# Gated cross-attention followed by a quantised gated feed-forward block

A Trainium2 kernel in raw Bass, and a series of changes to it. Each change is traced through the code, then its result is given.

The kernel carves one SBUF arena into overlapping byte ranges with `view` and uses eight PSUM banks as scratch. Five hand-written engine programs share it: the tensor engine transposes and multiplies, the vector and scalar engines evacuate PSUM and normalise, Pool reduces over partitions, and SP moves data. A prologue prepares the context keys and values and quantises, transposes and stores the gate weights; attention then runs over 8 chunks of 4 tiles in a skewed software pipeline, followed by the feed-forward passes. One-off results are ordered by the running counts `steps`, `asteps` and `psteps`, and repeated ones by event semaphores awaited at `at(n)`, which is offset by `LEAD` so that waits on items before the first can pass. DMAs count 16 per transfer, in most cases on a semaphore kept for each slot.

## The inputs

The reference program's inputs, by name, type and shape:

~~~text
x: float32 [2, 2048, 512]
ctx_1024: float32 [2, 128, 512]
mask_BxS2_bk0: bool [2, 128]
g_xattn: float32 [1]
g_ffn: float32 [1]
L0_xattn_rms_scale: float32 [512]
L0_xattn_q_w: float32 [4, 512, 128]
L0_xattn_kv_w: float32 [2, 1, 512, 128]
L0_xattn_out_w: float32 [4, 128, 512]
L0_ffn_w_gate: float32 [1536, 512]
L0_ffn_w_up: float32 [1536, 512]
L0_ffn_w_down: float32 [512, 1536]
~~~

## The kernel

This version passes the check below. Parts that the changes do not touch are left out, as marked.

~~~python
import concourse.bass as bass
from concourse import mybir
from contextlib import ExitStack
P = 128
BATCH, SEQ, D = 2, 2048, 512
CTX, NH, HD = 128, 4, 128
FF = 1536
BLOCK = 32
KD = D // P
OT = FF // P
TILES = BATCH * SEQ // P
CHUNK = 512
TPC = CHUNK // P
CHUNKS = TILES // TPC
PAIR = 2 * CHUNK
UPC = OT // 2
UNITS = CHUNKS * UPC
QMAX = 32767.0
QMAX4 = 7.0
TINY = 1e-12
MASK_FILL = -2.3819763e38
LEAD = 8
KB = 1024
def at(n):
    return n + 1 + LEAD
def flamingo_kernel(nc, x, ctx_in, mask, g_xattn, g_ffn, rms_scale, q_w, kv_w, out_w, w_gate, w_up, w_down,
# ... lines 27 to 29 left out
    ALU, ACT, AX = mybir.AluOpType, mybir.ActivationFunctionType, mybir.AxisListType
    SIZE = {F32: 4, F16: 2, I16: 2, U16: 2, I32: 4, U8: 1}
    h_dram = nc.dram_tensor("h_scratch", (CHUNKS, P, TPC, D), F32, kind="Internal").ap()
    g_dram = nc.dram_tensor("gate_scratch", (UNITS, P, PAIR), F32, kind="Internal").ap()
    u_dram = nc.dram_tensor("up_scratch", (UNITS, P, PAIR), F32, kind="Internal").ap()
    wg_dram = nc.dram_tensor("w_gate_parts", (OT, P, 2, KD, P), F16, kind="Internal").ap()
    wu_dram = nc.dram_tensor("w_up_parts", (OT, P, 2, KD, P), F16, kind="Internal").ap()
    wd_dram = nc.dram_tensor("w_down_parts", (3, KD, P, 2, KD, P), F16, kind="Internal").ap()
    es = ExitStack()
    with es:
        arena = es.enter_context(nc.sbuf_tensor("arena", [P, 207 * KB // 4], F32))
        banks = [es.enter_context(nc.psum_tensor(f"bank{i}", [P, 512], F32)) for i in range(8)]
        def sem(name):
            return es.enter_context(nc.semaphore(name))
        def view(at_byte, shape, dt):
            n = SIZE[dt]
            for s in shape:
                n *= s
            assert at_byte % 4 == 0 and n % 4 == 0 and at_byte + n <= 207 * KB, (at_byte, shape)
            v = arena[:, at_byte // 4:(at_byte + n) // 4]
            if dt != F32:
                v = v.bitcast(dt)
            if len(shape) > 1:
                names = "abcde"[:len(shape)]
                v = v.rearrange(f"p ({' '.join(names)}) -> p {' '.join(names)}",
                                **{c: s for c, s in zip(names[1:], shape[1:])})
            return v
        H = view(0, [TILES, D], F32)
# ... lines 58 to 90 left out
        gg_acc, gg_run = small([2 * UPC]), small([2 * UPC])
        p_acc, p_peak = small([2]), small([UNITS])
        WRAW = view(144 * KB, [OT, D], F32)
        W_HI = view(88 * KB, [2, 3, D], F16)
        W_QI = view(94 * KB, [2, 3, D], I16)
        W_LO = view(94 * KB, [2, 3, D], F16)
        W_T = view(100 * KB, [2, 2, KD, P], F16)
        V_RAW = view(184 * KB, [3, D], F32)
        V_QI = view(190 * KB, [3, D], I16)
        V_LO = view(190 * KB, [3, D], F16)
        V_HI = view(193 * KB, [3, D], F16)
        V_T = view(196 * KB, [3, 2, KD, P], F16)
        M_RAW = view(152 * KB, [2, 2, D], F32)
        M_SUM = view(194 * KB, [2, M_GROUPS * 2], F32)
        STATS = 64 * KB
        BN_X = view(STATS, [TILES, 6], F32)
        BN_H = view(STATS + 768, [TILES, 6], F32)
# ... lines 108 to 110 left out
        W_BMAX, W_RECIP, W_BSCALE = (view(STATS + 4672 + 768 * i, [OT, D // BLOCK], F32) for i in range(3))
        RK = view(STATS + 6976, [2, HD // 2], F32)
        QC = view(72 * KB, [2, NH, CHUNK], F32)
        QS = view(88 * KB, [2, NH, CHUNK], F32)
        XN = view(104 * KB, [TPC, D], F32)
        VWP = view(112 * KB, [BATCH, 2, NH, D], F16)
        QWP = view(128 * KB, [2, KD, NH, HD], F16)
        XTC = view(136 * KB, [2, 2, KD, CHUNK], F16)
        QJUNK = view(112 * KB, [KD, NH, HD], F32)
        VJUNK = view(112 * KB, [BATCH, NH, D], F32)
        VW = view(72 * KB, [BATCH, NH, D], F32)
        SC = view(160 * KB, [2, NH, CTX], F32)
        EX = view(164 * KB, [2, NH, CTX], F32)
        PT = view(168 * KB, [2, 2, NH, P], F16)
        QW = view(172 * KB, [KD, NH, HD], F32)
        KT1 = view(180 * KB, [BATCH, CTX], F32)
        KT2 = view(181 * KB, [BATCH, CTX], F32)
        KVW = view(182 * KB, [2, KD, HD], F32)
        OW = view(186 * KB, [NH, D], F32)
        TAB = view(186 * KB, [2, 2, CHUNK], F32)
        CX = view(194 * KB, [BATCH, D], F32)
        CXT = view(198 * KB, [KD, CTX], F32)
        VT = view(200 * KB, [BATCH, CTX], F32)
        KN = view(201 * KB, [BATCH, CTX], F32)
        KR = view(202 * KB, [BATCH, HD], F32)
        KR2 = view(198 * KB, [BATCH, HD], F32)
        KM = view(199 * KB, [2, BATCH, HD // 2], F32)
        MB = view(203 * KB, [BATCH, CTX], F32)
        a0 = STATS + 1536 + 2560 + 64
        MU8 = view(a0, [BATCH, CTX], U8)
        RMS = view(a0 + 256, [KD], F32)
        st_c = [view(a0 + 288 + 8 * i, [BATCH], F32) for i in range(6)]
        NMX = view(a0 + 352, [2, NH], F32)
        RSUM = view(a0 + 384, [2, NH], F32)
        RINV = view(a0 + 416, [2, NH], F32)
# ... lines 146 to 149 left out
        XT = view(72 * KB, [CHUNKS, 2, KD, CHUNK], F16)
        G = view(0, [UNITS, PAIR], I16)
        W = view(136 * KB, [OT, 2, KD, P], F16)
        STG = view(160 * KB, [3, 2, CHUNK], F32)
        XI = view(172 * KB, [TPC, D], I16)
        XH = view(176 * KB, [TPC, D], F16)
        XL = view(180 * KB, [TPC, D], F16)
        GB = view(172 * KB, [6, PAIR], F32)
        SQ = view(196 * KB, [2, PAIR], U16)
        GQ = view(200 * KB, [2, PAIR], I16)
        LU = view(96 * KB, [UPC, PAIR], F32)
        UR = view(172 * KB, [6, PAIR], F32)
        UA = view(196 * KB, [3, PAIR], I16)
        AB = view(128 * KB, [3, PAIR], I16)
        OH = view(96 * KB, [2, OT, CHUNK], F16)
        OL = view(120 * KB, [2, OT, CHUNK], F16)
        WD = view(144 * KB, [3, KD, 2, KD, P], F16)
        UB = view(168 * KB, [3, PAIR], F32)
        HB = view(180 * KB, [2, TPC, D], F32)
        UI = view(196 * KB, [2, PAIR], I16)
        OI = view(200 * KB, [2, PAIR], I16)
        def col(v, n):
            return v[:, bass.ds(n, 1)]
        bank16 = [b[:, :].bitcast(F16).rearrange("p (a k c) -> p a k c", a=2, k=KD) for b in banks]
        bank4 = [b[:, :].rearrange("p (a c) -> p a c", a=4) for b in banks]
        TB, QB, LB, PB, OB = (0, 1), (2, 3), (4, 5), 6, 7
        XB, WB = 6, 7
        MM = 6
# ... lines 178 to 181 left out
        ld_tab = [sem(f"ld_tab{i}") for i in range(2)]
        ld_wu = [sem(f"ld_wu{i}") for i in range(3)]
        ld_gb = [sem(f"ld_gb{i}") for i in range(6)]
        ld_ur = [sem(f"ld_ur{i}") for i in range(6)]
        ld_ub = [sem(f"ld_ub{i}") for i in range(3)]
        ld_hb = [sem(f"ld_hb{i}") for i in range(2)]
        st_w = [sem(f"st_w{i}") for i in range(2)]
        st_wt = [sem(f"st_wt{i}") for i in range(3)]
        st_h, st_lu = sem("st_h"), sem("st_lu")
        st_stg = [sem(f"st_stg{i}") for i in range(3)]
        st_out = [sem(f"st_out{i}") for i in range(2)]
        idents = sem("idents")
        steps = sem("vector_steps")
# ... lines 195 to 199 left out
        def event(name):
            counted[name] = sem(name)
            return counted[name]
# ... lines 203 to 228 left out
        def ahead(j, i, d):
            if isinstance(j, int) and 8 * j + i + d >= TILES:
                return None
            e, tt = divmod(i + d, TPC)
            return j * 2 + e, e % 2, tt, (j + e // 2) // 2
        @block.vector
        def _(dve):
# ... lines 236 to 239 left out
            def step(ins, mark=None):
                n_steps[0] += 1
                ins.then_inc(steps, 1)
                dve.wait_ge(steps, n_steps[0])
                if mark:
                    marks[mark] = n_steps[0]
            def rsqrt(y, a, root, t, mark, act_step):
                marks[mark] = n_steps[0]
                dve.wait_ge(asteps, act_step)
                step(nc.vector.reciprocal(y, root))
                step(nc.vector.tensor_tensor(t, y, y, ALU.mult))
                step(nc.vector.tensor_tensor(t, t, a, ALU.mult))
                step(nc.vector.tensor_scalar(t, t, -0.5, 1.5, ALU.mult, ALU.add))
                step(nc.vector.tensor_tensor(y, y, t, ALU.mult))
# ... lines 254 to 261 left out
            def scale_of(s, inv, peak, qmax):
                step(nc.vector.tensor_scalar(s, peak, 1.0 / qmax, TINY, ALU.mult, ALU.max))
                step(nc.vector.reciprocal(inv, s))
            def power_scale(peak, power, scale, undo):
                step(nc.vector.tensor_scalar(power, peak, 1e-30, None, ALU.max))
                step(nc.vector.tensor_scalar(power.bitcast(I32), power.bitcast(I32), 0x7F800000, None,
                                             ALU.bitwise_and))
                step(nc.vector.reciprocal(scale, power))
                step(nc.vector.tensor_scalar(scale, scale, 16384.0, None, ALU.mult))
                step(nc.vector.tensor_scalar(undo, power, 1.0 / 16384.0, None, ALU.mult))
            def by_block(v):
                return v.rearrange("p s (b e) -> p (s b) e", e=BLOCK)
            def over_block(v):
                return v.rearrange("p s b -> p (s b)").unsqueeze(2).broadcast_to([P, 3 * D // BLOCK, BLOCK])
            def quantise_weights(g, raw, ints, recip, scale, slots):
                dve.wait_ge(wtrans, at((g - slots) * 3 + 2))
                nc.vector.tensor_tensor(by_block(ints), by_block(raw), over_block(recip), ALU.mult).then_inc(wq_ready, 1)
                dve.wait_ge(wq_ready, at(g))
                nc.vector.tensor_tensor(by_block(raw), by_block(ints), over_block(scale), ALU.mult).then_inc(ws_ready, 1)
            def weights_low(g, raw, low, high):
                dve.wait_ge(ws_ready, at(g))
                dve.wait_ge(whi_ready, at(g))
                nc.vector.tensor_tensor(low, raw, high, ALU.subtract).then_inc(wlo_ready, 1)
            def quantise_gate(g):
                w = slice(3 * g, 3 * g + 3)
                quantise_weights(g, WRAW[:, w], W_QI[:, g % 2], W_RECIP[:, w], W_BSCALE[:, w], 2)
            def gate_low(g):
                weights_low(g, WRAW[:, 3 * g:3 * g + 3], W_LO[:, g % 2], W_HI[:, g % 2])
            dve.wait_ge(ld_ctx, 16 * N_CTX)
# ... lines 291 to 316 left out
            HH = HD // 2
            kcos, ksin = (RK[:, i].unsqueeze(1).broadcast_to([P, BATCH, HH]) for i in range(2))
            k1, k2 = KN[:, :, 0:HH], KN[:, :, HH:]
            r1, r2 = KR[:, :, 0:HH], KR[:, :, HH:]
            dve.wait_ge(asteps, AS["knvt1"])
            step(nc.vector.tensor_tensor(r1, k1, kcos, ALU.mult))
            step(nc.vector.tensor_tensor(KM[:, 0], k2, ksin, ALU.mult))
            step(nc.vector.tensor_tensor(r1, r1, KM[:, 0], ALU.subtract))
            step(nc.vector.tensor_tensor(r2, k2, kcos, ALU.mult))
            step(nc.vector.tensor_tensor(KM[:, 1], k1, ksin, ALU.mult))
            step(nc.vector.tensor_tensor(r2, r2, KM[:, 1], ALU.add))
            step(nc.vector.tensor_copy(KR2[:, :, 0:HH], r2))
            step(nc.vector.tensor_scalar(KR2[:, :, HH:], r1, -1.0, None, ALU.mult), "kr")
            dve.wait_ge(peaks, PK["w_gate"])
            power_scale(w_all[:, 0:1], w_pow[:, 0:1], w_scale[:, 0:1], w_undo[:, 0:1])
            step(nc.vector.tensor_scalar(W_BSCALE, W_BSCALE, w_scale[:, 0:1], None, ALU.mult))
            quantise_gate(0)
            quantise_gate(1)
            dve.wait_ge(asteps, AS["vsum1"])
            step(nc.vector.tensor_reduce(v_row[:, 1:2], v_sum, axis=AX.X, op=ALU.max), "vw_row")
            gate_low(0)
            gate_low(1)
            quantise_gate(2)
            quantise_gate(3)
            dve.wait_ge(peaks, PK["vw"])
            power_scale(v_all[:, 1:2], v_pow[:, 1:2], v_scale[:, 1:2], v_undo[:, 1:2])
            marks["vw_scale"] = n_steps[0]
            dve.wait_ge(asteps, AS["tanh"])
            step(nc.vector.tensor_scalar(o_gate, v_undo[:, 1:2], gates[:, 0:1], 1.0 / PROB_SCALE, ALU.mult,
                                         ALU.mult))
            gate_low(2)
            gate_low(3)
            def x_moments(first, end):
                for n in range(first, end):
                    if n % TPC == 0:
                        dve.wait_ge(ld_x[n // TPC], 16)
                    n_steps[0] += 1
                    nc.vector.bn_stats(BN_X[:, n, :], H[:, n, :]).then_inc(steps, 1)
            def x_norms(part, first, end):
                t = slice(first, end)
                a, root, y, z, mean, var, fac = (v[:, t] for v in (ra, rb, rc, rd, mean_x, var_x, r_x))
                dve.wait_ge(steps, n_steps[0])
                moments(BN_X[:, t], mean, var, a, root)
                step(nc.vector.tensor_scalar(a, var, 1e-5, None, ALU.add))
                rsqrt(y, a, root, z, f"var_x{part}", AS[f"root_var_x{part}"])
                step(nc.vector.tensor_tensor(a, y, y, ALU.mult))
                step(nc.vector.tensor_tensor(a, a, var, ALU.mult))
                step(nc.vector.tensor_scalar(a, a, 1e-6, None, ALU.add))
                rsqrt(fac, a, root, z, f"ms_x{part}", AS[f"root_ms_x{part}"])
                step(nc.vector.tensor_tensor(fac, fac, y, ALU.mult))
                step(nc.vector.scalar_tensor_tensor(nmr_x[:, t], mean, -1.0, fac, ALU.mult, ALU.mult), f"r_x{part}")
            x_moments(0, X_FIRST)
            x_norms(0, 0, X_FIRST)
            def xt_low(c, par, tt):
                n = c * TPC + tt
                dve.wait_ge(xtc_hi, at(n))
                part = XTC[:, par, :, :, tt * P:(tt + 1) * P]
                nc.vector.scalar_tensor_tensor(part[:, 1], bank4[TB[tt % 2]], XN_SCALE, part[:, 0], ALU.mult,
                                               ALU.subtract).then_inc(xtc_lo, 1)
            def mask_and_max(c, tt, b):
                m, s = c * TPC + tt, tt % 2
                dve.wait_ge(scores_ready, at(m))
                dve.wait_ge(exp_ready, at(m - 2))
                nc.vector.tensor_tensor(SC[:, s], bank4[LB[s]],
                                        MB[:, b, :].unsqueeze(1).broadcast_to([P, NH, CTX]),
                                        ALU.add).then_inc(masked, 1)
                dve.wait_ge(masked, at(m))
                nc.vector.tensor_reduce(NMX[:, s, :], SC[:, s], axis=AX.X, op=ALU.max,
                                        negate=True).then_inc(max_ready, 1)
            def normalise(c, tt):
                m, s = c * TPC + tt, tt % 2
                dve.wait_ge(exp_ready, at(m))
                nc.vector.reciprocal(RINV[:, s, :], RSUM[:, s, :]).then_inc(inv_ready, 1)
                dve.wait_ge(inv_ready, at(m))
                nc.vector.tensor_tensor(EX[:, s], EX[:, s], RINV[:, s, :].unsqueeze(2).broadcast_to([P, NH, CTX]),
                                        ALU.mult).then_inc(probs_ready, 1)
            def probs_low(c, tt):
                m, s = c * TPC + tt, tt % 2
                dve.wait_ge(pt_hi, at(m))
                nc.vector.scalar_tensor_tensor(PT[:, s, 1], bank4[PB], PROB_SCALE, PT[:, s, 0], ALU.mult,
                                               ALU.subtract).then_inc(pt_lo, 1)
            def rope(c, par, n, turn):
                q = c * NH + n
                dve.wait_ge(q_ready, at(q))
                if n == 0:
                    dve.wait_ge(ld_tab[par], (turn + 1) * 16)
                    dve.wait_ge(scores_ready, at(c * TPC - TPC - 1))
                for buf, k in ((QC, 0), (QS, 1)):
                    last = nc.vector.scalar_tensor_tensor(buf[:, par, n, :], banks[QB[n % 2]][:, :], q_undo,
                                                          TAB[:, par, k, :], ALU.mult, ALU.mult)
                last.then_inc(roped, 1)
            def residual(c, tt):
                m = c * TPC + tt
                dve.wait_ge(attn_ready, at(m))
                nc.vector.scalar_tensor_tensor(H[:, m, :], banks[OB][:, :], o_gate, H[:, m, :],
                                               ALU.mult, ALU.add).then_inc(h_ready, 1)
            def statistics(c, tt):
                m = c * TPC + tt
                dve.wait_ge(h_ready, at(m))
                nc.vector.bn_stats(BN_H[:, m, :], H[:, m, :])
                nc.vector.tensor_reduce(col(hmax, m), H[:, m, :], axis=AX.X, op=ALU.max)
                nc.vector.tensor_reduce(col(hmin, m), H[:, m, :], axis=AX.X, op=ALU.min).then_inc(h_stats, 1)
            def slot(j, i):
                c, par, tt, b = ahead(j, i, 0)
                nxt, row, head = ahead(j, i, 1), ahead(j, i, ROW_AHEAD), ahead(j, i, HEAD_AHEAD)
                if nxt:
                    mask_and_max(nxt[0], nxt[2], nxt[3])
                probs_low(c, tt)
                if row:
                    xt_low(*row[:3])
                if nxt:
                    normalise(nxt[0], nxt[2])
                if head:
                    rope(*head[:3], j + (i + HEAD_AHEAD) // (2 * NH))
                residual(c, tt)
                statistics(c, tt)
            for tt in range(TPC):
                xt_low(0, 0, tt)
            x_moments(X_FIRST, X_FIRST + 6)
            for i in range(2):
                dve.wait_ge(st_w[i], 16 * OT // 2)
            dve.wait_ge(gsteps, 3)
            for n in range(NH):
                rope(0, 0, n, 0)
                x_moments(X_FIRST + 6 + 2 * n, X_FIRST + 8 + 2 * n)
            for tt in range(TPC):
                xt_low(1, 1, tt)
            x_moments(X_FIRST + 14, TILES)
            x_norms(1, X_FIRST, TILES)
            rope(1, 1, 0, 0)
            xt_low(2, 0, 0)
            mask_and_max(0, 0, 0)
            normalise(0, 0)
            with dve.Fori(0, CHUNKS // 2 - 2) as j:
                for i in range(2 * TPC):
                    slot(j, i)
            for j in (CHUNKS // 2 - 2, CHUNKS // 2 - 1):
                for i in range(2 * TPC):
# ... lines 455 to 497 left out
            def block_scales(c, m):
# ... lines 499 to 502 left out
                dve.wait_ge(wb_ready, at(c * 4))
                nc.vector.tensor_scalar(scale, bmax, 1.0 / QMAX4, TINY, ALU.mult, ALU.max).then_inc(wb_ready, 1)
                dve.wait_ge(wb_ready, at(c * 4 + 1))
                nc.vector.reciprocal(recip, scale).then_inc(wb_ready, 1)
                dve.wait_ge(wb_ready, at(c * 4 + 2))
                nc.vector.tensor_scalar(scale, scale, w_scale[:, m:m + 1], None, ALU.mult).then_inc(wb_ready, 1)
                dve.wait_ge(wb_ready, at(c * 4 + 3))
            def gate_chunk(c, m, rows):
# ... lines 511 to 648 left out
        def _(act):
# ... lines 650 to 653 left out
            def step(ins, name):
                n_steps[0] += 1
                assert AS[name] == n_steps[0], name
                ins.then_inc(asteps, 1)
            def root_of(mark, name, out_, in_):
                act.wait_ge(steps, marks[mark])
                step(nc.scalar.activation(out_, in_, ACT.Sqrt), name)
            def weights_high(g, raw, high, slots):
                act.wait_ge(ws_ready, at(g))
                act.wait_ge(wtrans, at((g - slots) * 3 + 2))
                nc.scalar.activation(high, raw, ACT.Copy).then_inc(whi_ready, 1)
            act.wait_ge(ld_ctx, 16 * N_CTX)
            step(nc.scalar.activation(gates, gates, ACT.Tanh), "tanh")
            root_of("ms_c", "root_c", st_c[4], st_c[3])
            act.wait_ge(steps, marks["rms"])
            for k in range(KD):
                last = nc.scalar.activation(KVW[:, :, k], KVW[:, :, k], ACT.Copy, scale=RMS[:, k:k + 1])
            step(last, "kvw")
            def take_cxt(b):
                act.wait_ge(psteps, PS[f"cxt{b}"] if b == 0 else max(PS["cxt1"], PS["kv0"]))
                step(nc.scalar.activation(CXT, bank4[b], ACT.Copy), f"cxt{b}")
            def take_kv(b):
                act.wait_ge(psteps, PS[f"kv{b}"])
                nc.scalar.activation(KN[:, b], banks[CTX_KB[b]][:, 0:CTX], ACT.Copy)
                step(nc.scalar.activation(VT[:, b], banks[CTX_VB[b]][:, 0:CTX], ACT.Copy), f"knvt{b}")
# ... lines 679 to 684 left out
            take_cxt(1)
            act.wait_ge(asteps, AS["qw"])
            step(nc.scalar.activation(QJUNK, QW, ACT.Abs, accum_out=v_row[:, 0:1]), "qsum")
            take_kv(1)
            act.wait_ge(steps, marks["qw_scale"])
            step(nc.scalar.activation(QW, QW, ACT.Copy, scale=v_scale[:, 0:1]), "qws")
            act.wait_ge(asteps, AS["qws"])
            step(nc.scalar.activation(QWP[:, 0], QW, ACT.Copy), "qwh")
            for b in range(BATCH):
# ... lines 694 to 697 left out
                for n in range(NH):
                    act.wait_ge(psteps, PS[f"vw{b}{n}"])
                    step(nc.scalar.activation(VW[:, b, n, :], banks[VWB[b][n]][:, :], ACT.Copy), f"vw{b}{n}")
                weights_high(b, WRAW[:, 3 * b:3 * b + 3], W_HI[:, b], 2)
            for b in range(BATCH):
                act.wait_ge(asteps, AS[f"vw{b}{NH - 1}"])
                step(nc.scalar.activation(VJUNK[:, b], VW[:, b], ACT.Abs, accum_out=v_sum[:, b:b + 1]), f"vsum{b}")
            for g in range(4):
                for n in range(3 * g, 3 * g + 3):
                    act.wait_ge(wtrans, at(n))
                    if n >= 2:
                        act.wait_ge(st_w[n % 2], 16 * (n // 2))
                    nc.scalar.activation(W_T[:, n % 2], bank16[4 + n % 2], ACT.Copy).then_inc(wt_ready, 1)
                if g < 2:
                    weights_high(g + 2, WRAW[:, 3 * g + 6:3 * g + 9], W_HI[:, g % 2], 2)
            act.wait_ge(steps, marks["vw_scale"])
            for b in range(BATCH):
                step(nc.scalar.activation(VW[:, b], VW[:, b], ACT.Copy, scale=v_scale[:, 1:2]), f"vws{b}")
                act.wait_ge(asteps, AS[f"vws{b}"])
                step(nc.scalar.activation(VWP[:, b, 0], VW[:, b], ACT.Copy), f"vwh{b}")
            x_parts = (slice(0, X_FIRST), slice(X_FIRST, TILES))
            root_of("var_x0", "root_var_x0", rb[:, x_parts[0]], ra[:, x_parts[0]])
            root_of("ms_x0", "root_ms_x0", rb[:, x_parts[0]], ra[:, x_parts[0]])
            def norm_tile(c, tt):
                n = c * TPC + tt
                act.wait_ge(xn_trans, at(n - TPC))
                nc.scalar.activation(XN[:, tt, :], H[:, n, :], ACT.Identity, bias=col(nmr_x, n),
                                     scale=col(r_x, n)).then_inc(xn_ready, 1)
            def take_xt(c, par, tt):
                n = c * TPC + tt
                act.wait_ge(xn_trans, at(n))
                act.wait_ge(q_ready, at(c * NH - NH - 1))
                nc.scalar.activation(XTC[:, par, 0, :, tt * P:(tt + 1) * P], bank4[TB[tt % 2]], ACT.Copy,
                                     scale=XN_SCALE).then_inc(xtc_hi, 1)
            def exps(c, tt):
                m, s = c * TPC + tt, tt % 2
                act.wait_ge(max_ready, at(m))
                act.wait_ge(probs_trans, at(m - 2))
                for n in range(NH):
                    last = nc.scalar.activation(EX[:, s, n, :], SC[:, s, n, :], ACT.Exp, bias=NMX[:, s, n:n + 1],
                                                accum_out=RSUM[:, s, n:n + 1])
                last.then_inc(exp_ready, 1)
            def take_pt(c, tt):
                m, s = c * TPC + tt, tt % 2
                act.wait_ge(probs_trans, at(m))
                act.wait_ge(attn_ready, at(m - 2))
                nc.scalar.activation(PT[:, s, 0], bank4[PB], ACT.Copy, scale=PROB_SCALE).then_inc(pt_hi, 1)
            act.wait_ge(steps, marks["r_x0"])
            for tt in range(TPC):
                norm_tile(0, tt)
            for tt in range(TPC):
                take_xt(0, 0, tt)
                norm_tile(1, tt)
            for tt in range(TPC):
                take_xt(1, 1, tt)
            norm_tile(2, 0)
            take_xt(2, 0, 0)
            norm_tile(2, 1)
            root_of("var_x1", "root_var_x1", rb[:, x_parts[1]], ra[:, x_parts[1]])
            root_of("ms_x1", "root_ms_x1", rb[:, x_parts[1]], ra[:, x_parts[1]])
            act.wait_ge(steps, marks["r_x1"])
            exps(0, 0)
            def slot(j, i):
                c, par, tt, b = ahead(j, i, 0)
                nxt, row, norm = ahead(j, i, 1), ahead(j, i, ROW_AHEAD), ahead(j, i, ROW_AHEAD + 1)
                take_pt(c, tt)
                if row:
                    take_xt(*row[:3])
                if nxt:
                    exps(nxt[0], nxt[2])
                if norm:
                    norm_tile(norm[0], norm[2])
                if not isinstance(j, int) or j < M_GROUPS // 2:
                    g, (m, half) = j * 2 + i // 4, divmod(i % 4, 2)
                    if i % 4 == 0:
                        act.wait_ge(ld_peak, (g + 1) * 32)
                    piece = M_RAW[:, m, half]
                    nc.scalar.activation(piece, piece, ACT.Abs,
                                         accum_out=col(M_SUM[:, m], g * 2 + half)).then_inc(w_summed, 1)
            with act.Fori(0, CHUNKS // 2 - 2) as j:
                for i in range(2 * TPC):
# ... lines 779 to 783 left out
            def take_x(n, c, tt, bank=XB):
                act.wait_ge(x_trans, at(n))
                nc.scalar.activation(XT[:, c, :, :, tt * P:(tt + 1) * P], bank16[bank],
                                     ACT.Copy).then_inc(xt_ready, 1)
            def take_v(c, s):
                act.wait_ge(wtrans, at((c + 4) * 3 + s))
                act.wait_ge(st_wt[s], (c + 1) * 16)
                nc.scalar.activation(V_T[:, s], bank16[WB], ACT.Copy).then_inc(wt_ready, 1)
            def take_mm(c, o, late=False):
                n, k = c * OT + o, o // 2
                act.wait_ge(mm_ready, at(n))
                if late:
                    nc.scalar.activation(LU[:, k, bass.ts(o % 2, CHUNK)], banks[o % MM][:, :],
                                         ACT.Copy).then_inc(stg_ready, 1)
                    return
                if o % 2 == 0:
                    act.wait_ge(stg_peaked, at(c * UPC + k - 3))
                    act.wait_ge(st_stg[k % 3], (c * (UPC // 3) + k // 3 + 1) * 16)
                nc.scalar.activation(STG[:, k % 3, o % 2, :], banks[o % MM][:, :], ACT.Copy).then_inc(stg_ready, 1)
            for tt in range(TPC):
                take_x(tt, 0, tt, FIRST_XB[tt % 2])
# ... lines 805 to 815 left out
            gate_chunk(CHUNKS - 1, rows=False)
            act.wait_ge(steps, marks["c_g"])
            step(nc.scalar.activation(top_i, g_all[:, 1:2], ACT.Copy, scale=c_g), "top_i")
            act.wait_ge(asteps, AS["top_i"])
            step(nc.scalar.activation(top_sig, top_i, ACT.Sigmoid, scale=s_g), "top_sig")
            for s in range(3):
                act.wait_ge(st_wt[s], (CHUNKS + 1) * 16)
            with act.Fori(0, CHUNKS // 2) as c:
                for k in range(2 * UPC):
                    q = c * (2 * UPC) + k
                    act.wait_ge(ld_gb[k % 6], (c * 2 + k // 6 + 1) * 16)
                    act.wait_ge(gg_peaked, at(q - 2))
                    nc.scalar.activation(GQ[:, k % 2, :], GB[:, k % 6, :], ACT.Copy, scale=c_g).then_inc(gi_ready, 1)
                    take_mm(c + CHUNKS, k)
                    act.wait_ge(gi_ready, at(q))
                    nc.scalar.activation(GB[:, k % 6, :], GQ[:, k % 2, :], ACT.Sigmoid, scale=s_g).then_inc(sig_ready, 1)
            act.wait_ge(g_kept, at(UNITS - 1))
            def second_half(c, late=False):
# ... lines 834 to 868 left out
        def _(pe):
# ... lines 870 to 874 left out
            def step(ins, name):
                n_steps[0] += 1
                assert PS[name] == n_steps[0], name
                ins.then_inc(psteps, 1)
# ... lines 879 to 899 left out
            for b in range(BATCH):
                pe.wait_ge(steps, marks["kr"])
                nc.tensor.transpose(bank4[4 + b][:, 0, :], KR[:, b], ident)
                step(nc.tensor.transpose(bank4[4 + b][:, 1, :], KR2[:, b], ident), f"kt{b}")
            pe.wait_ge(ld_ow, 16)
            for b in range(BATCH):
                for n in range(NH):
                    pe.wait_ge(asteps, AS["knvt1"] if (b, n) < (1, 2) else AS[f"vw0{n - 2}"])
                    step(nc.tensor.matmul(banks[VWB[b][n]][:, :], VT[:, b], OW[:, n, :], start=True, stop=True),
                         f"vw{b}{n}")
            pe.wait_ge(asteps, AS["kt1"])
            for n in range(OT):
                g, s = n // 3, n % 3
                transpose_weights(g, n, W_HI[:, g % 2, s], W_LO[:, g % 2, s], 4 + n % 2, n - 2)
            pe.wait_ge(wt_ready, at(OT - 1))
            pe.wait_ge(asteps, AS["vw13"])
            def transposes(c, tt):
                n = c * TPC + tt
                pe.wait_ge(xn_ready, at(n))
                pe.wait_ge(xtc_lo, at(n - 2))
                for k in range(KD):
                    last = nc.tensor.transpose(bank4[TB[tt % 2]][:, k, :], XN[:, tt, k * P:(k + 1) * P], ident)
                last.then_inc(xn_trans, 1)
            def query(c, par, n):
                pe.wait_ge(xtc_lo, at(c * TPC + TPC - 1))
                pe.wait_ge(roped, at(c * NH + n - 2))
                i = 0
                for a, x_part in ((0, 0), (0, 1), (1, 0)):
                    for k in range(KD):
                        last = nc.tensor.matmul(banks[QB[n % 2]][:, :], QWP[:, a, k, n, :], XTC[:, par, x_part, k, :],
                                                start=i == 0, stop=i == 3 * KD - 1)
                        i += 1
                last.then_inc(q_ready, 1)
            def scores(c, par, tt, b):
                m, s = c * TPC + tt, tt % 2
                pe.wait_ge(roped, at(c * NH + NH - 1))
                pe.wait_ge(masked, at(m - 2))
                for n in range(NH):
                    nc.tensor.matmul(bank4[LB[s]][:, n, :], QC[:, par, n, tt * P:(tt + 1) * P], KT1[:, b, :],
                                     start=True, stop=False)
                    last = nc.tensor.matmul(bank4[LB[s]][:, n, :], QS[:, par, n, tt * P:(tt + 1) * P], KT2[:, b, :],
                                            start=False, stop=True)
                last.then_inc(scores_ready, 1)
# ... lines 943 to 960 left out
            def slot(j, i):
                c, par, tt, b = ahead(j, i, 0)
                row, head, score = ahead(j, i, ROW_AHEAD), ahead(j, i, HEAD_AHEAD), ahead(j, i, 2)
                probs(c, tt)
                if row:
                    transposes(row[0], row[2])
                if head:
                    query(*head[:3])
                output(c, tt, b)
                if score:
                    scores(*score)
            for tt in range(TPC):
                transposes(0, tt)
            pe.wait_ge(gsteps, 1)
            for n in range(NH):
                query(0, 0, n)
            for tt in range(TPC):
                transposes(1, tt)
            scores(0, 0, 0, 0)
            transposes(2, 0)
            query(1, 1, 0)
            scores(0, 0, 1, 0)
            pe.wait_ge(gsteps, 3)
            with pe.Fori(0, CHUNKS // 2 - 2) as j:
                for i in range(2 * TPC):
                    slot(j, i)
# ... lines 987 to 1042 left out
            pe.wait_ge(ld_wd, 48)
            pe.wait_ge(stg_ready, at(2 * CHUNKS * OT - 1))
            down(0, 0)
            down(1, 1)
# ... lines 1047 to 1050 left out
        def _(pool):
            pool.memset(ident, 0.0).then_inc(idents, 1)
            pool.memset(ident16, 0.0).then_inc(idents, 1)
            pool.wait_ge(idents, 2)
# ... lines 1055 to 1057 left out
            RMAX = bass.bass_isa.ReduceOp.max
            def over_partitions(mark, row, all_):
                pool.wait_ge(steps, marks[mark])
                pool.partition_all_reduce(all_, row, P, RMAX).then_inc(peaks, 1)
            pool.wait_ge(asteps, AS["qsum"])
            pool.partition_all_reduce(v_all[:, 0:1], v_row[:, 0:1], P, RMAX).then_inc(peaks, 1)
            over_partitions("w_row", w_row[:, 0:1], w_all[:, 0:1])
            pool.wait_ge(asteps, AS["qwh"])
            nc.gpsimd.tensor_tensor(QWP[:, 1], QW, QWP[:, 0], ALU.subtract).then_inc(gsteps, 1)
            over_partitions("vw_row", v_row[:, 1:2], v_all[:, 1:2])
            for b in range(BATCH):
                pool.wait_ge(asteps, AS[f"vwh{b}"])
                nc.gpsimd.tensor_tensor(VWP[:, b, 1], VW[:, b], VWP[:, b, 0], ALU.subtract).then_inc(gsteps, 1)
            for mark, row, all_ in (("w_rows", w_row[:, 1:3], w_all[:, 1:3]), ("x_row", x_row, x_all),
                                    ("g_row", g_row, g_all), ("gg_row", gg_row, gg_all), ("u_row", u_row, u_all),
# ... lines 1073 to 1075 left out
        def _(sp):
# ... lines 1077 to 1092 left out
                sp.dma_start(WRAW[:, 3 * g:3 * g + 3], gate_src[g]).then_inc(ld_w[g], 16)
            sp.dma_start(OW, out_w.rearrange("n h d -> h n d")).then_inc(ld_ow, 16)
            for c in range(CHUNKS):
                sp.dma_start(H[:, c * TPC:(c + 1) * TPC, :], x_src[c]).then_inc(ld_x[c], 16)
            for n in range(OT):
                sp.wait_ge(wt_ready, at(n))
                sp.dma_start(wg_dram[n], W_T[:, n % 2]).then_inc(st_w[n % 2], 16)
            sp.wait_ge(psteps, PS["vw13"])
            for par in range(2):
                sp.dma_start(TAB[:, par], rope_q[par]).then_inc(ld_tab[par], 16)
            with sp.Fori(0, CHUNKS // 2 - 1) as j:
                for par in range(2):
                    c = j * 2 + par
# ... lines 1106 to 1111 left out
                    sp.wait_ge(h_ready, at(c * TPC + TPC - 1))
                    sp.dma_start(h_dram[c], H[:, bass.ds(c * TPC, TPC), :]).then_inc(st_h, 16)
            sp.wait_ge(roped, at(CHUNKS * NH - 1))
            sp.dma_start(V_RAW, up_src[0]).then_inc(ld_v, 16)
            sp.wait_ge(q_ready, at(CHUNKS * NH - 1))
            sp.wait_ge(w_summed, at(4 * M_GROUPS - 1))
            for i in range(2):
                sp.wait_ge(st_w[i], 16 * OT // 2)
            sp.dma_start(W, wg_dram.rearrange("o p a k c -> p o a k c")).then_inc(ld_wg, 16)
            for c in (CHUNKS - 2, CHUNKS - 1):
                sp.wait_ge(h_ready, at(c * TPC + TPC - 1))
                sp.dma_start(h_dram[c], H[:, c * TPC:(c + 1) * TPC, :]).then_inc(st_h, 16)
            def store(c, k, dst, q):
                sp.wait_ge(stg_ready, at(c * OT + 2 * k + 1))
                sp.dma_start(dst[q], STG[:, k % 3].rearrange("p a b -> p (a b)")).then_inc(st_stg[k % 3], 16)
            def gate_chunk(c, parts, nxt, last=False):
                for k in range(UPC):
                    if last and k % 2:
                        i = k // 2
                        sp.wait_ge(mm_ready, at(c * OT + 4 * i + 3))
                        sp.dma_start(W[:, 4 * i:4 * i + 4],
                                     wu_dram[4 * i:4 * i + 4].rearrange("o p a k c -> p o a k c")).then_inc(ld_wu[i], 16)
# ... lines 1134 to 1137 left out
                    for s in range(3):
                        if V_AT[s] // 2 == k:
                            sp.wait_ge(wt_ready, at((c + 4) * 3 + s))
                            sp.dma_start(parts[s], V_T[:, s]).then_inc(st_wt[s], 16)
            def up_parts(c):
                return [wu_dram[c * 3 + s] for s in range(3)]
            def down_parts(c):
                return [wd_dram[s, c - 4] for s in range(3)]
# ... lines 1146 to 1178 left out
            def load_up(q, k):
                sp.dma_start(UR[:, k, :], u_dram[q]).then_inc(ld_ur[k], 16)
            for k in (3, 4, 5):
                load_up(k, k)
            for k in range(UPC):
                sp.wait_ge(stg_ready, at((2 * CHUNKS - 1) * OT + 2 * k + 1))
                sp.dma_start(u_dram[UNITS - UPC + k], LU[:, k, :]).then_inc(st_lu, 16)
            sp.wait_ge(sq2_ready, at(UNITS - 1))
            for k in range(3):
                load_up(k, k)
            sp.wait_ge(mm_ready, at(2 * CHUNKS * OT - 1))
            sp.wait_ge(stg_peaked, at(2 * UNITS - 1))
            for s in range(3):
# ... lines 1192 to 1205 left out
            def up_units(c):
                for k in range(UPC):
                    sp.wait_ge(ui_ready, at(c * UPC + k - 3))
                    sp.dma_start(UB[:, k % 3, :], u_dram[c * UPC + k]).then_inc(ld_ub[k % 3], 16)
# ... lines 1210 to 1226 left out
N_CTX = 8
M_GROUPS = 6
def _numbered(names):
    return {name: i + 1 for i, name in enumerate(names)}
PS = _numbered(["cxt0", "kv0", "cxt1", "kv1", "kt0", "kt1"] + [f"vw{b}{n}" for b in range(BATCH) for n in range(NH)])
AS = _numbered(["tanh", "root_c", "kvw", "cxt0", "qw", "knvt0", "cxt1", "qsum", "knvt1", "qws", "qwh", "kt0", "kt1"]
# ... lines 1233 to 1235 left out
PK = _numbered(["qw", "w_gate", "vw", "w_up_down", "x", "gate", "product", "up", "output"])
CTX_KB, CTX_VB = (2, 6), (3, 7)
VWB = ((0, 1, 2, 3), (6, 7, 0, 1))
FIRST_XB = (5, 6)
X_FIRST = 12
V_AT = (9, 10, 11)
ROW_AHEAD, HEAD_AHEAD = 9, 5
XN_SCALE = 1024.0
PROB_SCALE = 4096.0
DVE_ABS, ACT_ABS = (2, 5), (0, 1, 3, 4)
def late_group(i):
    return isinstance(i, int) and i == 0
ACT_EVENTS = {"w_summed", "whi_ready", "wt_ready", "xn_ready", "xtc_hi", "exp_ready", "pt_hi", "xt_ready", "stg_ready", "gi_ready",
              "sig_ready", "sig2_ready", "ua_ready", "pab_ready", "ui_ready"}
PE_EVENTS = {"w_transposed", "xn_transposed", "q_ready", "scores_ready", "probs_transposed", "attn_ready",
             "x_transposed", "mm_ready", "down_ready"}
DVE_EVENTS = {"wb_ready", "wq_ready", "ws_ready", "wlo_ready", "xtc_lo", "pt_lo", "roped", "masked", "max_ready", "inv_ready",
# ... lines 1253 to 1255 left out
_INS = ["x", "ctx_1024", "mask_BxS2_bk0", "g_xattn", "g_ffn", "L0_xattn_rms_scale", "L0_xattn_q_w", "L0_xattn_kv_w",
# ... lines 1257 to 1262 left out
    def table(first, count):
        radians = np.arange(first, first + count, dtype=np.float32)[:, None] / timescale
        r = radians.astype(np.float64)
        return np.cos(r), np.sin(r)
# ... lines 1267 to 1272 left out
def kernel(**inputs):
# ... lines 1274 to 1280 left out
    for name, a in given:
        arrays[f"in_{name}"] = a
        args.append(nc.dram_tensor(f"in_{name}", a.shape, mybir.dt.from_np(a.dtype), kind="ExternalInput").ap())
    args.append(nc.dram_tensor("out_0", (BATCH, SEQ, D), mybir.dt.float32, kind="ExternalOutput").ap())
# ... lines 1285 to 1288 left out
~~~

## The check

Each version is built for the chip and then run in the instruction-level simulator with its race detector on. The run must end, and the outputs must be finite and agree with the reference within bounds. A version can fail by a data race (a PSUM bank conflict among them), a semaphore race, a deadlock, NaN or inf, wrong values, a read of memory that it has not written, or a refusal by the build. The simulator fills memory that was never written with NaN and refuses most reads of bytes that still belong to an earlier tile.

## Change 1, to the kernel above

~~~diff
--- before.py
+++ after.py
@@ -94,7 +94,7 @@
         W_HI = view(88 * KB, [2, 3, D], F16)
         W_QI = view(94 * KB, [2, 3, D], I16)
         W_LO = view(94 * KB, [2, 3, D], F16)
-        W_T = view(100 * KB, [2, 2, KD, P], F16)
+        W_T = view(100 * KB, [4, 2, KD, P], F16)
         V_RAW = view(184 * KB, [3, D], F32)
         V_QI = view(190 * KB, [3, D], I16)
         V_LO = view(190 * KB, [3, D], F16)
@@ -185,7 +185,7 @@
         ld_ur = [sem(f"ld_ur{i}") for i in range(6)]
         ld_ub = [sem(f"ld_ub{i}") for i in range(3)]
         ld_hb = [sem(f"ld_hb{i}") for i in range(2)]
-        st_w = [sem(f"st_w{i}") for i in range(2)]
+        st_w = [sem(f"st_w{i}") for i in range(4)]
         st_wt = [sem(f"st_wt{i}") for i in range(3)]
         st_h, st_lu = sem("st_h"), sem("st_lu")
         st_stg = [sem(f"st_stg{i}") for i in range(3)]
@@ -327,31 +327,34 @@
             step(nc.vector.tensor_tensor(r2, r2, KM[:, 1], ALU.add))
             step(nc.vector.tensor_copy(KR2[:, :, 0:HH], r2))
             step(nc.vector.tensor_scalar(KR2[:, :, HH:], r1, -1.0, None, ALU.mult), "kr")
+            def x_moments(first, end):
+                for n in range(first, end):
+                    if n % TPC == 0:
+                        dve.wait_ge(ld_x[n // TPC], 16)
+                    n_steps[0] += 1
+                    nc.vector.bn_stats(BN_X[:, n, :], H[:, n, :]).then_inc(steps, 1)
             dve.wait_ge(peaks, PK["w_gate"])
             power_scale(w_all[:, 0:1], w_pow[:, 0:1], w_scale[:, 0:1], w_undo[:, 0:1])
             step(nc.vector.tensor_scalar(W_BSCALE, W_BSCALE, w_scale[:, 0:1], None, ALU.mult))
             quantise_gate(0)
             quantise_gate(1)
+            gate_low(0)
+            x_moments(0, 4)
             dve.wait_ge(asteps, AS["vsum1"])
             step(nc.vector.tensor_reduce(v_row[:, 1:2], v_sum, axis=AX.X, op=ALU.max), "vw_row")
-            gate_low(0)
             gate_low(1)
-            quantise_gate(2)
-            quantise_gate(3)
             dve.wait_ge(peaks, PK["vw"])
             power_scale(v_all[:, 1:2], v_pow[:, 1:2], v_scale[:, 1:2], v_undo[:, 1:2])
             marks["vw_scale"] = n_steps[0]
             dve.wait_ge(asteps, AS["tanh"])
             step(nc.vector.tensor_scalar(o_gate, v_undo[:, 1:2], gates[:, 0:1], 1.0 / PROB_SCALE, ALU.mult,
                                          ALU.mult))
+            quantise_gate(2)
+            x_moments(4, 10)
+            quantise_gate(3)
             gate_low(2)
+            x_moments(10, X_FIRST)
             gate_low(3)
-            def x_moments(first, end):
-                for n in range(first, end):
-                    if n % TPC == 0:
-                        dve.wait_ge(ld_x[n // TPC], 16)
-                    n_steps[0] += 1
-                    nc.vector.bn_stats(BN_X[:, n, :], H[:, n, :]).then_inc(steps, 1)
             def x_norms(part, first, end):
                 t = slice(first, end)
                 a, root, y, z, mean, var, fac = (v[:, t] for v in (ra, rb, rc, rd, mean_x, var_x, r_x))
@@ -365,7 +368,6 @@
                 rsqrt(fac, a, root, z, f"ms_x{part}", AS[f"root_ms_x{part}"])
                 step(nc.vector.tensor_tensor(fac, fac, y, ALU.mult))
                 step(nc.vector.scalar_tensor_tensor(nmr_x[:, t], mean, -1.0, fac, ALU.mult, ALU.mult), f"r_x{part}")
-            x_moments(0, X_FIRST)
             x_norms(0, 0, X_FIRST)
             def xt_low(c, par, tt):
                 n = c * TPC + tt
@@ -433,8 +435,8 @@
             for tt in range(TPC):
                 xt_low(0, 0, tt)
             x_moments(X_FIRST, X_FIRST + 6)
-            for i in range(2):
-                dve.wait_ge(st_w[i], 16 * OT // 2)
+            for i in range(4):
+                dve.wait_ge(st_w[i], 16 * OT // 4)
             dve.wait_ge(gsteps, 3)
             for n in range(NH):
                 rope(0, 0, n, 0)
@@ -705,16 +707,15 @@
             for g in range(4):
                 for n in range(3 * g, 3 * g + 3):
                     act.wait_ge(wtrans, at(n))
-                    if n >= 2:
-                        act.wait_ge(st_w[n % 2], 16 * (n // 2))
-                    nc.scalar.activation(W_T[:, n % 2], bank16[4 + n % 2], ACT.Copy).then_inc(wt_ready, 1)
+                    if n >= 4:
+                        act.wait_ge(st_w[n % 4], 16 * (n // 4))
+                    nc.scalar.activation(W_T[:, n % 4], bank16[4 + n % 2], ACT.Copy).then_inc(wt_ready, 1)
                 if g < 2:
                     weights_high(g + 2, WRAW[:, 3 * g + 6:3 * g + 9], W_HI[:, g % 2], 2)
-            act.wait_ge(steps, marks["vw_scale"])
-            for b in range(BATCH):
-                step(nc.scalar.activation(VW[:, b], VW[:, b], ACT.Copy, scale=v_scale[:, 1:2]), f"vws{b}")
-                act.wait_ge(asteps, AS[f"vws{b}"])
-                step(nc.scalar.activation(VWP[:, b, 0], VW[:, b], ACT.Copy), f"vwh{b}")
+                    act.wait_ge(steps, marks["vw_scale"])
+                    step(nc.scalar.activation(VW[:, g], VW[:, g], ACT.Copy, scale=v_scale[:, 1:2]), f"vws{g}")
+                    act.wait_ge(asteps, AS[f"vws{g}"])
+                    step(nc.scalar.activation(VWP[:, g, 0], VW[:, g], ACT.Copy), f"vwh{g}")
             x_parts = (slice(0, X_FIRST), slice(X_FIRST, TILES))
             root_of("var_x0", "root_var_x0", rb[:, x_parts[0]], ra[:, x_parts[0]])
             root_of("ms_x0", "root_ms_x0", rb[:, x_parts[0]], ra[:, x_parts[0]])
@@ -743,6 +744,8 @@
                 act.wait_ge(attn_ready, at(m - 2))
                 nc.scalar.activation(PT[:, s, 0], bank4[PB], ACT.Copy, scale=PROB_SCALE).then_inc(pt_hi, 1)
             act.wait_ge(steps, marks["r_x0"])
+            for i in range(4):
+                act.wait_ge(st_w[i], 16 * OT // 4)
             for tt in range(TPC):
                 norm_tile(0, tt)
             for tt in range(TPC):
@@ -1096,7 +1099,7 @@
                 sp.dma_start(H[:, c * TPC:(c + 1) * TPC, :], x_src[c]).then_inc(ld_x[c], 16)
             for n in range(OT):
                 sp.wait_ge(wt_ready, at(n))
-                sp.dma_start(wg_dram[n], W_T[:, n % 2]).then_inc(st_w[n % 2], 16)
+                sp.dma_start(wg_dram[n], W_T[:, n % 4]).then_inc(st_w[n % 4], 16)
             sp.wait_ge(psteps, PS["vw13"])
             for par in range(2):
                 sp.dma_start(TAB[:, par], rope_q[par]).then_inc(ld_tab[par], 16)
@@ -1115,8 +1118,8 @@
             sp.dma_start(V_RAW, up_src[0]).then_inc(ld_v, 16)
             sp.wait_ge(q_ready, at(CHUNKS * NH - 1))
             sp.wait_ge(w_summed, at(4 * M_GROUPS - 1))
-            for i in range(2):
-                sp.wait_ge(st_w[i], 16 * OT // 2)
+            for i in range(4):
+                sp.wait_ge(st_w[i], 16 * OT // 4)
             sp.dma_start(W, wg_dram.rearrange("o p a k c -> p o a k c")).then_inc(ld_wg, 16)
             for c in (CHUNKS - 2, CHUNKS - 1):
                 sp.wait_ge(h_ready, at(c * TPC + TPC - 1))
~~~

The change doubles `W_T` and `st_w` to four slots, moves several `x_moments`, `gate_low` and `quantise_gate` calls, and interleaves the `VW` scaling with the weight copies. Two things are to be checked: whether every write of `XN` or `QS` into bytes of the larger `W_T` follows the `st_w` stores of them, and whether the new orders on the vector and scalar engines leave every `ws_ready`, `wtrans` and `vw_scale` wait satisfiable.

`W_T` now covers 100 to 108 KB in four 2 KB slots. Slots 0 and 1 lie under the last two heads of `QS[:, 1]`, slots 2 and 3 under `XN[:, 0]` and `XN[:, 1]`. Each `st_w[i]` receives three stores, 48 in all, and `16 * OT // 4` is 48. ACT waits for all four before `norm_tile(0, tt)`, and DVE before its first `rope`. Slot reuse waits for `16 * (n // 4)`, one store per earlier use. Every overlay therefore follows the stores.

`gate_low(0)` and `gate_low(1)` need `weights_high(0)` and `weights_high(1)`, which ACT issues before the sums and which follow from `quantise_gate(0)` and `quantise_gate(1)`. DVE passes `vsum1` between the two calls and the Pool peak after them, and sets `vw_scale`. `quantise_gate(2)` then waits for the group 0 transposes (`wtrans` index 2), so ACT's `weights_high(2)` is fed and its `vw_scale` wait is already met. ACT goes on to group 1, whose transposes reach index 5 and release `quantise_gate(3)`, then `weights_high(3)`. `gate_low(2)` and `gate_low(3)` come after both `quantise_gate` calls. Each wait names earlier work, so no circle forms.

Verdict: it passes the check.

Result: the version passed the check.

## Change 2, to the kernel above

~~~diff
--- before.py
+++ after.py
@@ -117,7 +117,7 @@
         QWP = view(128 * KB, [2, KD, NH, HD], F16)
         XTC = view(136 * KB, [2, 2, KD, CHUNK], F16)
         QJUNK = view(112 * KB, [KD, NH, HD], F32)
-        VJUNK = view(112 * KB, [BATCH, NH, D], F32)
+        VJUNK = view(112 * KB, [NH, D], F32)
         VW = view(72 * KB, [BATCH, NH, D], F32)
         SC = view(160 * KB, [2, NH, CTX], F32)
         EX = view(164 * KB, [2, NH, CTX], F32)
@@ -701,7 +701,7 @@
                 weights_high(b, WRAW[:, 3 * b:3 * b + 3], W_HI[:, b], 2)
             for b in range(BATCH):
                 act.wait_ge(asteps, AS[f"vw{b}{NH - 1}"])
-                step(nc.scalar.activation(VJUNK[:, b], VW[:, b], ACT.Abs, accum_out=v_sum[:, b:b + 1]), f"vsum{b}")
+                step(nc.scalar.activation(VJUNK, VW[:, b], ACT.Abs, accum_out=v_sum[:, b:b + 1]), f"vsum{b}")
             for g in range(4):
                 for n in range(3 * g, 3 * g + 3):
                     act.wait_ge(wtrans, at(n))
~~~

The change shrinks `VJUNK` from one slot per batch to a single slot that both `ACT.Abs` activations write as their elementwise output. Two things are to be checked: whether the second activation's write of `VJUNK` is ordered after the first's by a wait such as that on `vw13`, and whether the later writes of `VWP` over the same bytes follow both activations.

Both passes of the loop now write all 8 KB of `VJUNK`, from 112 to 120 KB. The first waits for `AS["vw03"]`, the second for `AS["vw13"]`. `asteps` counts the scalar engine's steps in program order, and all eight `vw{b}{n}` steps are issued before either sum. `vw13` is therefore the step just before `vsum0`, and a wait for it says nothing of `vsum0` itself. No other wait stands between the two activations. The scalar engine page states that back-to-back ACTIVATEs overlap, so issue order does not supply the missing completion. The second write of `VJUNK` is unordered against the first.

The later overlay is sound: `VWP[:, b, 0]` is written after a wait for `AS[f"vws{b}"]`, a step numbered above both sums, and Pool writes `VWP[:, b, 1]` after `vwh{b}`.

No printed line reads `VJUNK`, and the two `accum_out` columns are distinct, so no printed result depends on which write lands last. The race detector still sees two writes of the same bytes with no synchronisation between them, at the second `ACT.Abs`.

Verdict: it fails with a data race.

Result: the version failed with a data race.

~~~text
RaceCondition: Single-core race (core 0)
WRITE(arena) without proper synchronization with prior op WRITE(arena) which is Activation instruction #34, but this WRITE is only synchronized with Activation instructions through #32.
Prior Instruction I-3253 : ACT Activation wait:S[scalar_steps]>=17 out=[dt.float32@arena_set+28672:[[52992, 128], [1, 2048]], dt.float32@arena_set+17549:[[52992, 128], [1, 1]]] in=[dt.float32@arena_set+18432:[[52992, 128], [1, 2048]], 0, 1, 0] func=ActivationFunctionType.Abs  update:S[scalar_steps]++1
Current Instruction I-3255 : ACT Activation wait:S[scalar_steps]>=21 out=[dt.float32@arena_set+28672:[[52992, 128], [1, 2048]], dt.float32@arena_set+17550:[[52992, 128], [1, 1]]] in=[dt.float32@arena_set+20480:[[52992, 128], [1, 2048]], 0, 1, 0] func=ActivationFunctionType.Abs  update:S[scalar_steps]++1
~~~

## Change 3, on top of change 1

~~~diff
--- before.py
+++ after.py
@@ -441,13 +441,12 @@
             for n in range(NH):
                 rope(0, 0, n, 0)
                 x_moments(X_FIRST + 6 + 2 * n, X_FIRST + 8 + 2 * n)
-            for tt in range(TPC):
-                xt_low(1, 1, tt)
+                xt_low(1, 1, n)
             x_moments(X_FIRST + 14, TILES)
+            xt_low(2, 0, 0)
+            rope(1, 1, 0, 0)
+            mask_and_max(0, 0, 0)
             x_norms(1, X_FIRST, TILES)
-            rope(1, 1, 0, 0)
-            xt_low(2, 0, 0)
-            mask_and_max(0, 0, 0)
             normalise(0, 0)
             with dve.Fori(0, CHUNKS // 2 - 2) as j:
                 for i in range(2 * TPC):
@@ -756,10 +755,11 @@
             norm_tile(2, 0)
             take_xt(2, 0, 0)
             norm_tile(2, 1)
+            exps(0, 0)
             root_of("var_x1", "root_var_x1", rb[:, x_parts[1]], ra[:, x_parts[1]])
             root_of("ms_x1", "root_ms_x1", rb[:, x_parts[1]], ra[:, x_parts[1]])
             act.wait_ge(steps, marks["r_x1"])
-            exps(0, 0)
+            nc.scalar.activation(st_c[4], ident[:, 0:BATCH], ACT.Exp)
             def slot(j, i):
                 c, par, tt, b = ahead(j, i, 0)
                 nxt, row, norm = ahead(j, i, 1), ahead(j, i, ROW_AHEAD), ahead(j, i, ROW_AHEAD + 1)
@@ -977,10 +977,9 @@
             pe.wait_ge(gsteps, 1)
             for n in range(NH):
                 query(0, 0, n)
-            for tt in range(TPC):
-                transposes(1, tt)
+                transposes(1, n)
+            transposes(2, 0)
             scores(0, 0, 0, 0)
-            transposes(2, 0)
             query(1, 1, 0)
             scores(0, 0, 1, 0)
             pe.wait_ge(gsteps, 3)
~~~

The change interleaves `transposes(1, n)` with the first queries and `xt_low(1, 1, n)` with the first ropes, moves early chunk work ahead of the second `x_norms`, and adds an `ACT.Exp` from `ident` into `st_c[4]`. Two things are to be checked: whether the `xtc_lo`, `roped`, `xn_trans` and `q_ready` waits form no cycle, and whether `st_c[4]` has no pending reader when it is overwritten.

On PE the order is now query 0, transpose 0, query 1, transpose 1 and so on; on DVE it is rope 0, low 0, rope 1, low 1. `query(0, 0, n)` waits for `roped` index n − 2, and `transposes(1, n)` for `xtc_lo` index n + 2. So query 2 needs rope 0, transpose 2 needs `xt_low(1, 1, 0)`, query 3 needs rope 1 and transpose 3 needs `xt_low(1, 1, 1)`. In return rope n needs query n, and low n needs `take_xt(1, 1, n)`, hence transpose n. Every arrow points back in this sequence. `transposes(2, 0)` needs `xtc_lo` index 6, `query(1, 1, 0)` index 7, and both are issued by DVE before it asks for their results. `exps(0, 0)` precedes the roots and gets `max_ready` from `mask_and_max(0, 0, 0)`, which precedes `x_norms`.

`st_c[4]` is printed only as the output of `root_c`. A root is read by `rsqrt` through `step`, which counts in `steps`. The overwrite follows `act.wait_ge(steps, marks["r_x1"])`, so every vector step up to that mark has completed. The input is identity entries, giving 1 or e.

Verdict: it passes the check.

Result: the version passed the check.

## Change 4, on top of change 1

~~~diff
--- before.py
+++ after.py
@@ -444,10 +444,10 @@
             for tt in range(TPC):
                 xt_low(1, 1, tt)
             x_moments(X_FIRST + 14, TILES)
+            xt_low(2, 0, 0)
+            rope(1, 1, 0, 0)
+            mask_and_max(0, 0, 0)
             x_norms(1, X_FIRST, TILES)
-            rope(1, 1, 0, 0)
-            xt_low(2, 0, 0)
-            mask_and_max(0, 0, 0)
             normalise(0, 0)
             with dve.Fori(0, CHUNKS // 2 - 2) as j:
                 for i in range(2 * TPC):
@@ -756,10 +756,11 @@
             norm_tile(2, 0)
             take_xt(2, 0, 0)
             norm_tile(2, 1)
+            exps(0, 0)
             root_of("var_x1", "root_var_x1", rb[:, x_parts[1]], ra[:, x_parts[1]])
             root_of("ms_x1", "root_ms_x1", rb[:, x_parts[1]], ra[:, x_parts[1]])
             act.wait_ge(steps, marks["r_x1"])
-            exps(0, 0)
+            nc.scalar.activation(st_c[4], ident[:, 0:BATCH], ACT.Exp)
             def slot(j, i):
                 c, par, tt, b = ahead(j, i, 0)
                 nxt, row, norm = ahead(j, i, 1), ahead(j, i, ROW_AHEAD), ahead(j, i, ROW_AHEAD + 1)
~~~

The change moves `xt_low(2, 0, 0)`, `rope(1, 1, 0, 0)`, `mask_and_max(0, 0, 0)` and `exps(0, 0)` ahead of the second `x_norms` and its roots, and adds an `ACT.Exp` from `ident` into `st_c[4]`. Two things are to be checked: whether the `max_ready`, `scores_ready` and `asteps` waits can all be met in the new orders, and whether `st_c[4]` is free and `ident` written by then.

`mask_and_max(0, 0, 0)` waits for `scores_ready` index 0, which `scores(0, 0, 0, 0)` supplies once the four ropes of chunk 0 are counted, and those precede it on DVE. `xt_low(2, 0, 0)` needs `take_xt(2, 0, 0)`, which ACT issues ahead of `exps(0, 0)`. `rope(1, 1, 0, 0)` needs `q_ready` index 4 from `query(1, 1, 0)`, whose `xtc_lo` index 7 comes from `xt_low(1, 1, 3)`, also earlier. So DVE raises `max_ready` before `x_norms` asks through `asteps` for the two roots, and ACT, released by it, passes `exps(0, 0)` and issues them next. `normalise(0, 0)` waits for `exp_ready` from an `exps(0, 0)` that ACT issued before those roots. No wait depends on work behind it.

`st_c[4]` is printed once, as the output of `root_c`; roots are consumed by `rsqrt` in counted steps, and the new activation stands behind `marks["r_x1"]`, by which time all earlier counted steps have completed. ACT has by then waited on `xn_trans` index 8, for transposes that themselves use `ident`, so `ident` is in place. Its entries are 0 and 1, whose exponentials are finite.

Verdict: it passes the check.

Result: the version passed the check.
